# A change to a kernel

A Trainium2 kernel in raw Bass. Each change is traced through the code before it is run; then its result is given, and at the end why.

## The inputs

From the reference program:

~~~python
kernel_name = 'mk_vit_tower_d1_tok_img768_r4_2c705b'
~~~

The reference program's inputs, by name, type and shape:

~~~text
x: float32 [32, 3, 96, 96]
L0_tok_W1: float32 [768, 768]
L0_tok_b1: float32 [768]
L0_tok_W2: float32 [768, 192]
L0_tok_b2: float32 [192]
L0_attn_W_qkv: float32 [192, 4608]
L0_attn_b_qkv: float32 [4608]
L0_attn_W_proj: float32 [1536, 192]
L0_attn_b_proj: float32 [192]
L0_ffn_gate_weight: float32 [16, 192]
L0_ffn_Wg: float32 [16, 768, 192]
L0_ffn_Wu: float32 [16, 768, 192]
L0_ffn_Wd: float32 [16, 192, 768]
L0_ffn_Ws_g: float32 [384, 192]
L0_ffn_Ws_u: float32 [384, 192]
L0_ffn_Ws_d: float32 [192, 384]
~~~

## The kernel

This version passes the check below. Parts that the changes do not touch are left out, as marked.

~~~python
from contextlib import ExitStack
import concourse.bass as bass
import concourse.mybir as mybir
F32 = mybir.dt.float32
BF16 = mybir.dt.bfloat16
U32 = mybir.dt.uint32
ACT = mybir.ActivationFunctionType
ALU = mybir.AluOpType
AX = mybir.AxisListType
IMAGES, SEQ, D = 32, 36, 192
N = IMAGES * SEQ
PATCH = 16
IN_DIM = 3 * PATCH * PATCH
HID = 768
HEADS = 8
QKV = HEADS * D
E, F_EXP, TOP_K, F_SH = 16, 768, 2, 384
CAP = N * TOP_K // E
EPS = 1e-5
G = 288
NG = N // G
T = 96
NT = G // T
KI = IN_DIM // 128
KH = HID // 128
DM, DR = 128, D - 128
PAIR = 72
BP = 4
NB = G // 9 // BP
BW = BP * PAIR
NQK = 24
HC = CAP // 2
KF = F_EXP // 128
KS = F_SH // 128
ROUNDS = CAP // 8
LN_LINKS = 13
ds = bass.ds
def wait(eng, sem, value):
    if not isinstance(value, int) or value > 0:
        eng.wait_ge(sem, value)
class Chain:
    def __init__(self, eng, sem, start=0):
        self.eng, self.sem, self.n, self.off = eng, sem, start, 0
# ... lines 44 to 47 left out
    def loop(self, turn, per):
        self.n, self.per, self.off = 0, per, turn * per
    def end(self):
        assert self.n == self.per, (self.n, self.per)
def layer_norm(dve, link, src, ln, turn, s_var, s_std, xtok_free, s_xtok, spare):
    dve.memset(spare, 0.0)
    for t in range(NT):
        dve.bn_stats(ln["stats"][:, t, :], src(t)).then_inc(ln["s_stat"], 1)
    dve.wait_ge(ln["s_stat"], turn * NT + NT)
    dve.memset(spare, 0.0)
    for t in range(NT - 1):
        dve.bn_aggr(ln["mv"][:, t, :], ln["stats"][:, t, :])
    link(dve.bn_aggr(ln["mv"][:, NT - 1, :], ln["stats"][:, NT - 1, :]))
    ve, std, rs, rt = ln["ve"], ln["std"], ln["rs"], ln["rt"]
    dve.tensor_scalar(ve[:, :], ln["mv"][:, :, 1], EPS, None, ALU.add).then_inc(s_var, 1)
    dve.wait_ge(s_std, turn + 1)
    link(dve.reciprocal(rs[:, :], std[:, :]))
    link(dve.tensor_tensor(rt[:, :], rs[:, :], rs[:, :], ALU.mult))
    link(dve.tensor_tensor(rt[:, :], rt[:, :], ve[:, :], ALU.mult))
    link(dve.tensor_scalar(rt[:, :], rt[:, :], -0.5, 1.5, ALU.mult, ALU.add))
    link(dve.tensor_tensor(rs[:, :], rs[:, :], rt[:, :], ALU.mult))
    xtok_free()
    for t in range(NT):
        ins = dve.tensor_scalar(ln["xtok"][:, t, :], src(t), ln["mv"][:, t, 0:1], rs[:, t:t + 1],
                                ALU.subtract, ALU.mult)
        ins.then_inc(s_xtok, 1)
LN_LINKS = 6
def vit_moe_kernel(nc, xT, W1, b1, W2, b2, Wqk, bqk, Wv, bv, Wp, bp, blocks, gateT, Wgu, Wd, Wsgu, Wsd, out):
    with ExitStack() as ctx:
        def sb(name, shape, dt=F32):
            return ctx.enter_context(nc.sbuf_tensor(name, shape, dt))
        def sem(name):
            return ctx.enter_context(nc.semaphore(name))
        out_rows = out.rearrange("a b c -> (a b) c")
        v_dram = nc.dram_tensor("v_scratch", [N, QKV], F32, kind="Internal").ap()
        x3_dram = nc.dram_tensor("x3_scratch", [N, D], F32, kind="Internal").ap()
        ident = sb("ident", [128, 128])
        h_all = sb("h_all", [T, NG * NT, D])
        x2Tm = sb("x2Tm", [DM, N])
        x2Tr = sb("x2Tr", [DR, N])
        x3Tm = sb("x3Tm", [DM, N])
        x3Tr = sb("x3Tr", [DR, N])
# ... lines 90 to 94 left out
              "xtok": sb("xtok", [T, NT, D])}
        xtok, ve, std = ln["xtok"], ln["ve"], ln["std"]
        wqkm = sb("wqkm", [DM, NQK, 128])
        wqkr = sb("wqkr", [DR, NQK, 128])
        bqks = sb("bqks", [128, NQK])
# ... lines 100 to 103 left out
        B = [ctx.enter_context(nc.psum_tensor(f"bank{i}", [128, 512], F32)) for i in range(6)]
        ps67 = ctx.enter_context(nc.psum_tensor("bank67", [128, 1024], F32))
# ... lines 106 to 108 left out
        with ExitStack() as st:
            def sb(name, shape, dt=F32):
                return st.enter_context(nc.sbuf_tensor(name, shape, dt))
            def sem(name):
                return st.enter_context(nc.semaphore(name))
# ... lines 114 to 147 left out
            def _(sp):
                for g in range(NG):
                    sp.dma_start(xs[:, g, :, :], xT[g]).then_inc(s_x[g], 16)
                    if g == 0:
                        for m in range(KH):
                            sp.dma_start(w1[:, m, :, :], W1[m]).then_inc(s_w1[m], 16)
                        sp.dma_start(b1s[:, :], b1).then_inc(s_small, 16)
                        sp.dma_start(b2s[:, :], b2.partition_broadcast(T)).then_inc(s_small, 16)
                        sp.dma_start(bvs[:, :], bv.partition_broadcast(T)).then_inc(s_small, 16)
                        sp.dma_start(w2[:, :, :], W2).then_inc(s_w2v, 16)
                        sp.dma_start(wvm[:, :], Wv[0:DM, :]).then_inc(s_w2v, 16)
                        sp.dma_start(wvr[:, :], Wv[DM:D, :]).then_inc(s_w2v, 16)
                sp.dma_start(wqkm[:, :, :], Wqk[0:DM]).then_inc(s_watt, 16)
                sp.dma_start(wqkr[:, :, :], Wqk[DM:D]).then_inc(s_watt, 16)
                sp.dma_start(bqks[:, :], bqk).then_inc(s_watt, 16)
                sp.dma_start(wpm[:, :, :], Wp[0:DM]).then_inc(s_watt, 16)
                sp.dma_start(wpr[:, :, :], Wp[DM:D]).then_inc(s_watt, 16)
                sp.dma_start(bps[:, :], bp.partition_broadcast(T)).then_inc(s_watt, 16)
                sp.dma_start(blk[:, :], blocks).then_inc(s_watt, 16)
                with sp.Fori(0, NG) as g:
                    for t in range(NT):
                        sp.wait_ge(s_vsb, g * 9 + 3 * t + 3)
                        sp.dma_start(v_dram[ds(g * G + t * T, T), :], vtok[:, t, :]).then_inc(s_vout[t], 16)
                for t in range(NT):
                    sp.wait_ge(s_vout[t], 16 * NG)
                sp.wait_ge(s_watt, 7 * 16)
            @block.gpsimd
            def _(pool):
                pool.memset(pspare[:, :], 0.0)
                pool.memset(ident[:, :], 0.0).then_inc(s_id, 1)
                pool.wait_ge(s_id, 1)
                pool.affine_select(out=ident[:, :], in_=ident[:, :], compare_op=ALU.not_equal, fill=1.0, base=0,
                                   pattern=[[-1, 128]], channel_multiplier=1).then_inc(s_id, 1)
            @block.tensor
            def _(pe):
                def tok1(g):
                    for m in range(KH):
                        if isinstance(g, int) and g == 0:
                            pe.wait_ge(s_w1[m], 16)
                        wait(pe, s_hT, g * KH + m - 1)
                        for k in range(KI):
                            x = xs[:, ds(g, 1), k, :].rearrange("p a b -> p (a b)")
                            ins = pe.matmul(B[m % 2][:, 0:G], w1[:, m, k, :], x, start=(k == 0), stop=(k == KI - 1))
                        ins.then_inc(s_tok1, 1)
                def tok2(g):
                    pe.wait_ge(s_hT, g * KH + KH)
                    wait(pe, s_hsum, g)
                    for t in range(NT):
                        for k in range(KH):
                            ins = pe.matmul(tok_ps[:, t, :], hT[:, k, t * T:(t + 1) * T], w2[:, k, :],
                                            start=(k == 0), stop=(k == KH - 1))
                    ins.then_inc(s_tok2, 1)
                def turn_and_v(g):
                    pe.wait_ge(s_xtok, g * NT + NT)
                    wait(pe, s_x2a, g * 2)
                    wait(pe, s_x2d, g * 2)
                    for t in range(NT):
                        pe.transpose(B[2][:, t * T:(t + 1) * T], xtok[:, t, 0:DM], ident[0:T, 0:T])
                    for t in range(NT):
                        ins = pe.transpose(B[3][0:DR, t * T:(t + 1) * T], xtok[:, t, DM:D], ident[0:T, 0:T])
                    ins.then_inc(s_x2ps, 1)
                    pe.wait_ge(s_x2a, g * 2 + 1)
                    pe.wait_ge(s_x2d, g * 2 + 1)
                    for t in range(NT):
                        for c in range(3):
                            i = 3 * t + c
                            wait(pe, s_vsb, g * 9 + (i - 1 if i else 0))
                            o = B[4 + i % 2][0:T, :]
                            cs = slice(c * 512, (c + 1) * 512)
                            pe.matmul(o, x2gm[:, t * T:(t + 1) * T], wvm[:, cs], start=True, stop=False)
                            pe.matmul(o, x2gr[:, t * T:(t + 1) * T], wvr[:, cs],
                                      start=False, stop=True).then_inc(s_v, 1)
                pe.wait_ge(s_x[0], 16)
                tok1(0)
                pe.wait_ge(s_w2v, 48)
                pe.wait_ge(s_id, 2)
                for g in range(1, NG):
                    pe.wait_ge(s_x[g], 16)
                tok2(0)
                tok1(1)
                turn_and_v(0)
                with pe.Fori(1, NG - 1) as g:
                    tok2(g)
                    tok1(g + 1)
                    turn_and_v(g)
                tok2(NG - 1)
                turn_and_v(NG - 1)
            @block.scalar
            def _(act):
                def hidden(g, m):
                    act.wait_ge(s_tok1, g * KH + m + 1)
                    act.activation(hT[:, m, :], B[m % 2][:, 0:G], ACT.Relu, bias=b1s[:, m:m + 1]).then_inc(s_hT, 1)
                def root(g):
                    act.wait_ge(s_var, g + 1)
                    act.activation(std[:, :], ve[:, :], ACT.Sqrt).then_inc(s_std, 1)
                def turned(g):
                    act.wait_ge(s_x2ps, g + 1)
                    act.activation(x2gm[:, :], B[2][:, 0:G], ACT.Copy).then_inc(s_x2a, 1)
                    act.activation(x2Tm[:, ds(g * G, G)], B[2][:, 0:G], ACT.Copy).then_inc(s_x2a, 1)
                act.wait_ge(s_small, 48)
                for m in range(KH):
                    hidden(0, m)
                with act.Fori(0, NG - 1) as g:
                    hidden(g + 1, 0)
                    root(g)
                    for m in range(1, KH):
                        hidden(g + 1, m)
                    turned(g)
                root(NG - 1)
                turned(NG - 1)
            @block.vector
            def _(dve):
                link = Chain(dve, s_dve)
                dve.wait_ge(s_small, 48)
                def group(g):
                    link.loop(g, LN_LINKS + 1)
                    dve.wait_ge(s_tok2, g + 1)
                    dve.tensor_tensor(hsum[:, :, :], tok_ps, b2s[:, None, :].broadcast_to([T, NT, D]),
                                      ALU.add).then_inc(s_hsum, 1)
                    dve.wait_ge(s_hsum, g + 1)
                    link(dve.tensor_scalar(h_all[:, ds(g * NT, NT), :], hsum[:, :, :], 0.0, None, ALU.max))
                    def xtok_free():
                        wait(dve, s_x2ps, g)
                    layer_norm(dve, link, lambda t: h_all[:, ds(g * NT + t, 1), :].rearrange("p a d -> p (a d)"),
                               ln, g, s_var, s_std, xtok_free, s_xtok, spare)
                    dve.wait_ge(s_x2ps, g + 1)
                    dve.tensor_copy(x2gr[:, :], B[3][0:DR, 0:G]).then_inc(s_x2d, 1)
                    dve.tensor_copy(x2Tr[:, ds(g * G, G)], B[3][0:DR, 0:G]).then_inc(s_x2d, 1)
                    for t in range(NT):
                        wait(dve, s_vout[t], g * 16)
                        for c in range(3):
                            i = 3 * t + c
                            cs = slice(c * 512, (c + 1) * 512)
                            dve.wait_ge(s_v, g * 9 + i + 1)
                            dve.tensor_tensor(vtok[:, t, cs], B[4 + i % 2][0:T, :], bvs[:, cs],
                                              ALU.add).then_inc(s_vsb, 1)
                    link.end()
                group(0)
                with dve.Fori(1, NG) as g:
                    group(g)
        with ExitStack() as st:
            def sb(name, shape, dt=F32):
                return st.enter_context(nc.sbuf_tensor(name, shape, dt))
            def sem(name):
                return st.enter_context(nc.semaphore(name))
            qm = sb("qm", [DM, G, HEADS])
            qr = sb("qr", [DR, G, HEADS])
            km = sb("km", [DM, G, HEADS])
            kr = sb("kr", [DR, G, HEADS])
            vp = sb("vp", [PAIR, NB * BP, D])
            om = sb("om", [DM, G, HEADS])
            orr = sb("orr", [DR, G, HEADS])
            pr = sb("pr", [PAIR, 2, BP, PAIR])
            pt = sb("pt", [PAIR, 2, BW])
            mx = sb("mx", [PAIR, 2, BP])
            sm = sb("sm", [PAIR, 2, BP])
            ri = sb("ri", [PAIR, 2, BP])
            blkb = sb("blkb", [2, 2 * PAIR], BF16)
            s_blk = sem("s_blk")
            s_qk = sem("s_qk")
            s_qka = sem("s_qka")
            s_qkd = sem("s_qkd")
            s_vin = sem("s_vin")
            s_e = sem("s_e")
            s_max = sem("s_max")
            s_sub = sem("s_sub")
            s_exp = sem("s_exp")
            s_sum = sem("s_sum")
            s_rec = sem("s_rec")
            s_prob = sem("s_prob")
            s_at = sem("s_at")
            s_atsb = sem("s_atsb")
            s_o = sem("s_o")
            s_oa = sem("s_oa")
            s_od = sem("s_od")
            s_proj = sem("s_proj")
            s_hsum = sem("s_hsum2")
            s_var = sem("s_var2")
            s_std = sem("s_std2")
            s_xtok = sem("s_xtok2")
            s_x3out = sem("s_x3out")
            s_dve = sem("s_dve2")
            ln["s_stat"] = sem("s_stat2")
            block = st.enter_context(nc.Block())
            RING = NQK + 2
            HALF = RING // 2
            def items(g):
                return g * RING - 2 if not isinstance(g, int) or g > 0 else 0
            def halves(g):
                return g * HALF - 1 if not isinstance(g, int) or g > 0 else 0
            @block.sync
            def _(sp):
                def group(g):
                    wait(sp, s_o, g * NB)
                    sp.dma_start(vp[:, :, :], v_dram[ds(g * G, G), :].rearrange(
                        "(n t) (j d) -> (t j) n d", t=9, j=HEADS)).then_inc(s_vin, 16)
                    sp.wait_ge(s_xtok, g * NT + NT)
                    for t in range(NT):
                        sp.dma_start(x3_dram[ds(g * G + t * T, T), :], xtok[:, t, :]).then_inc(s_x3out, 16)
                group(0)
                with sp.Fori(1, NG) as g:
                    group(g)
                sp.wait_ge(s_x3out, 16 * NT * NG)
            @block.tensor
            def _(pe):
                def ring_free(g, i):
                    done = i // 2
                    if isinstance(g, int) and halves(g) + done == 0:
                        return
                    pe.wait_ge(s_qka if i % 2 == 0 else s_qkd, halves(g) + done)
                def x3_turn(g, at):
                    pe.wait_ge(s_xtok, g * NT + NT)
                    ring_free(g + 1, at)
                    ring_free(g + 1, at + 1)
                    for t in range(NT):
                        ins = pe.transpose(B[0][:, t * T:(t + 1) * T], xtok[:, t, 0:DM], ident[0:T, 0:T])
                    ins.then_inc(s_qk, 1)
                    for t in range(NT):
                        ins = pe.transpose(B[1][0:DR, t * T:(t + 1) * T], xtok[:, t, DM:D], ident[0:T, 0:T])
                    ins.then_inc(s_qk, 1)
                def scores(g, b):
                    if not isinstance(g, int) or g or b >= 2:
                        pe.wait_ge(s_sub, g * NB + b - 1)
                    for p in range(BP):
                        o = B[2 + b % 2][0:PAIR, p * PAIR:(p + 1) * PAIR]
                        ts = slice((b * BP + p) * 9, (b * BP + p + 1) * 9)
                        pe.matmul(o, blkb[:, 0:PAIR], blkb[:, PAIR:2 * PAIR], start=True, stop=False)
                        pe.matmul(o, qm[:, ts, :].rearrange("p t j -> p (t j)"),
                                  km[:, ts, :].rearrange("p t j -> p (t j)"), start=False, stop=False)
                        ins = pe.matmul(o, qr[:, ts, :].rearrange("p t j -> p (t j)"),
                                        kr[:, ts, :].rearrange("p t j -> p (t j)"), start=False, stop=True)
                    ins.then_inc(s_e, 1)
                def turn_probs(g, b):
                    pe.wait_ge(s_prob, g * NB + b + 1)
                    if not isinstance(g, int) or g or b >= 2:
                        pe.wait_ge(s_atsb, g * NB + b - 1)
                    for p in range(BP):
                        ins = pe.transpose(B[4 + b % 2][0:PAIR, p * PAIR:(p + 1) * PAIR], pr[:, b % 2, p, :],
                                           ident[0:PAIR, 0:PAIR])
                    ins.then_inc(s_at, 1)
                def weigh(g, b):
                    pe.wait_ge(s_atsb, g * NB + b + 1)
                    if not isinstance(g, int) or g or b:
                        pe.wait_ge(s_oa, g * NB + b)
                        pe.wait_ge(s_od, g * NB + b)
                    for p in range(BP):
                        cs = slice(p * PAIR, (p + 1) * PAIR)
                        pe.matmul(B[6][:, cs], vp[:, b * BP + p, 0:DM], pt[:, b % 2, cs], start=True, stop=True)
                        ins = pe.matmul(B[7][0:DR, cs], vp[:, b * BP + p, DM:D], pt[:, b % 2, cs],
                                        start=True, stop=True)
                    ins.then_inc(s_o, 1)
                def group(g):
                    first = isinstance(g, int)
                    for i in range(NQK):
                        ring_free(g, i)
                        pe.matmul(B[i % 2][:, 0:G], wqkm[:, i, :], x2Tm[:, ds(g * G, G)], start=True, stop=False)
                        pe.matmul(B[i % 2][:, 0:G], wqkr[:, i, :], x2Tr[:, ds(g * G, G)],
                                  start=False, stop=True).then_inc(s_qk, 1)
                    if not first:
                        x3_turn(g - 1, NQK)
                    pe.wait_ge(s_qka, halves(g) + NQK // 2)
                    pe.wait_ge(s_qkd, halves(g) + NQK // 2)
                    pe.wait_ge(s_vin, g * 16 + 16)
                    scores(g, 0)
                    scores(g, 1)
                    for b in range(NB + 1):
                        if b + 2 < NB:
                            scores(g, b + 2)
                        if b < NB:
                            turn_probs(g, b)
                        if b >= 1:
                            weigh(g, b - 1)
                    pe.wait_ge(s_oa, g * NB + NB)
                    pe.wait_ge(s_od, g * NB + NB)
                    for t in range(NT):
                        for j in range(HEADS):
                            pe.matmul(tok_ps[:, t, :], om[:, t * T:(t + 1) * T, j], wpm[:, j, :],
                                      start=(j == 0), stop=False)
                            ins = pe.matmul(tok_ps[:, t, :], orr[:, t * T:(t + 1) * T, j], wpr[:, j, :],
                                            start=False, stop=(j == HEADS - 1))
                    ins.then_inc(s_proj, 1)
                pe.wait_ge(s_watt, 7 * 16)
                pe.wait_ge(s_blk, 1)
# ... lines 431 to 435 left out
            def ring_item(eng, g, i, evac):
                eng.wait_ge(s_qk, items(g) + i + 1)
                m, r = (qm, qr) if i < NQK // 2 else (km, kr)
                p, w = (i % 12) // 3, i % 3
                wait(eng, s_e, g * NB)
                if w < 2:
                    return evac(m[:, :, 2 * p + w], B[i % 2][:, 0:G], bqks[:, i:i + 1])
                evac(r[:, :, 2 * p], B[i % 2][0:DR, 0:G], bqks[0:DR, i:i + 1])
                return evac(r[:, :, 2 * p + 1], B[i % 2][DR:128, 0:G], bqks[DR:128, i:i + 1])
            @block.scalar
            def _(act):
                def evac(o, i, bias):
                    return act.activation(o, i, ACT.Identity, bias=bias)
                def root(g):
                    act.wait_ge(s_var, g + 1)
                    act.activation(std[:, :], ve[:, :], ACT.Sqrt).then_inc(s_std, 1)
                def x3_main(g, at):
                    act.wait_ge(s_qk, items(g + 1) + at + 1)
                    act.activation(x3Tm[:, ds(g * G, G)], B[0][:, 0:G], ACT.Copy).then_inc(s_qka, 1)
                def group(g):
                    for i in range(0, NQK, 2):
                        ring_item(act, g, i, evac).then_inc(s_qka, 1)
                    if not isinstance(g, int):
                        x3_main(g - 1, NQK)
                    for s in range(NB + 2):
                        if s < NB:
                            act.wait_ge(s_sub, g * NB + s + 1)
                            act.activation(pr[:, s % 2, :, :], pr[:, s % 2, :, :], ACT.Exp).then_inc(s_exp, 1)
                        if 1 <= s <= NB:
                            b = s - 1
                            act.wait_ge(s_at, g * NB + b + 1)
                            if not isinstance(g, int) or b >= 2:
                                act.wait_ge(s_o, g * NB + b - 1)
                            act.activation(pt[:, b % 2, :], B[4 + b % 2][0:PAIR, 0:BW], ACT.Copy).then_inc(s_atsb, 1)
                        if s >= 2:
                            b = s - 2
                            act.wait_ge(s_o, g * NB + b + 1)
                            if not isinstance(g, int):
                                act.wait_ge(s_proj, g)
                            act.activation(om[:, b * 36:(b + 1) * 36, :].rearrange("p t j -> p (t j)"),
                                           B[6][:, 0:BW], ACT.Copy, scale=float(D) ** -0.5).then_inc(s_oa, 1)
                    root(g)
                group(0)
                with act.Fori(1, NG) as g:
                    group(g)
                x3_main(NG - 1, 0)
            @block.gpsimd
            def _(pool):
                with pool.Fori(0, NG) as g:
                    for b in range(NB):
                        pool.wait_ge(s_rec, g * NB + b + 1)
                        pool.tensor_tensor(pr[:, b % 2, :, :], pr[:, b % 2, :, :],
                                           ri[:, b % 2, :].unsqueeze(2).broadcast_to([PAIR, BP, PAIR]),
                                           ALU.mult).then_inc(s_prob, 1)
            @block.vector
            def _(dve):
                link = Chain(dve, s_dve)
                def evac(o, i, bias):
                    return dve.tensor_scalar(o, i, bias, None, ALU.add)
                def x3_rest(g, at):
                    dve.wait_ge(s_qk, items(g + 1) + at + 2)
                    dve.tensor_copy(x3Tr[:, ds(g * G, G)], B[1][0:DR, 0:G]).then_inc(s_qkd, 1)
                def group(g):
                    for i in range(1, NQK, 2):
                        ring_item(dve, g, i, evac).then_inc(s_qkd, 1)
                    if not isinstance(g, int):
                        x3_rest(g - 1, NQK)
                    for s in range(NB + 2):
                        if s < NB:
                            sc = B[2 + s % 2][0:PAIR, 0:BW].rearrange("p (n k) -> p n k", n=BP)
                            dve.wait_ge(s_e, g * NB + s + 1)
                            dve.tensor_reduce(mx[:, s % 2, :], sc, AX.X, ALU.max).then_inc(s_max, 1)
                            dve.wait_ge(s_max, g * NB + s + 1)
                            if not isinstance(g, int) or s >= 2:
                                dve.wait_ge(s_at, g * NB + s - 1)
                            dve.tensor_tensor(pr[:, s % 2, :, :], sc,
                                              mx[:, s % 2, :].unsqueeze(2).broadcast_to([PAIR, BP, PAIR]),
                                              ALU.subtract).then_inc(s_sub, 1)
                        if 1 <= s <= NB:
                            b = s - 1
                            dve.wait_ge(s_exp, g * NB + b + 1)
                            dve.tensor_reduce(sm[:, b % 2, :], pr[:, b % 2, :, :], AX.X, ALU.add).then_inc(s_sum, 1)
                            dve.wait_ge(s_sum, g * NB + b + 1)
                            if not isinstance(g, int) or b >= 2:
                                dve.wait_ge(s_prob, g * NB + b - 1)
                            dve.reciprocal(ri[:, b % 2, :], sm[:, b % 2, :]).then_inc(s_rec, 1)
                        if s >= 2:
                            b = s - 2
                            dve.wait_ge(s_o, g * NB + b + 1)
                            if not isinstance(g, int):
                                dve.wait_ge(s_proj, g)
                            dve.tensor_scalar(orr[:, b * 36:(b + 1) * 36, :].rearrange("p t j -> p (t j)"),
                                              B[7][0:DR, 0:BW], float(D) ** -0.5, None,
                                              ALU.mult).then_inc(s_od, 1)
                    link.loop(g, LN_LINKS + 1)
                    dve.wait_ge(s_proj, g + 1)
                    dve.tensor_tensor(hsum[:, :, :], tok_ps, bps[:, None, :].broadcast_to([T, NT, D]),
                                      ALU.add).then_inc(s_hsum, 1)
                    dve.wait_ge(s_hsum, g + 1)
                    hg = h_all[:, ds(g * NT, NT), :]
                    link(dve.tensor_tensor(hg, hg, hsum[:, :, :], ALU.add))
                    def xtok_free():
                        if not isinstance(g, int):
                            dve.wait_ge(s_qk, items(g) + RING)
                            dve.wait_ge(s_x3out, g * NT * 16)
                    layer_norm(dve, link, lambda t: h_all[:, ds(g * NT + t, 1), :].rearrange("p a d -> p (a d)"),
                               ln, g, s_var, s_std, xtok_free, s_xtok, spare)
                    link.end()
                dve.tensor_copy(blkb[:, :], blk[:, :]).then_inc(s_blk, 1)
                group(0)
                with dve.Fori(1, NG) as g:
                    group(g)
                x3_rest(NG - 1, 0)
        with ExitStack() as st:
            def sb(name, shape, dt=F32):
                return st.enter_context(nc.sbuf_tensor(name, shape, dt))
            def sem(name):
                return st.enter_context(nc.semaphore(name))
            gm = sb("gm", [DM, E])
# ... lines 555 to 562 left out
            sc = sb("sc", [E, N])
# ... lines 564 to 605 left out
            ITEMS = KF // 2
            @block.sync
            def _(sp):
                sp.dma_start(gm[:, :], gateT[0:DM, :]).then_inc(s_ws, 16)
                sp.dma_start(gr[:, :], gateT[DM:D, :]).then_inc(s_ws, 16)
                sp.dma_start(wsm[:, :], Wsgu[0:DM, :]).then_inc(s_ws, 16)
                sp.dma_start(wsr[:, :], Wsgu[DM:D, :]).then_inc(s_ws, 16)
                sp.dma_start(wsd[:, :, :], Wsd).then_inc(s_ws, 16)
                def load(e, u):
                    sp.dma_start(wgm[u][:, :], Wgu[ds(e, 1), 0:DM, :].rearrange("a p f -> (a p) f")).then_inc(s_we[u], 16)
                    sp.dma_start(wgr[u][:, :], Wgu[ds(e, 1), DM:D, :].rearrange("a p f -> (a p) f")).then_inc(s_we[u], 16)
                    sp.dma_start(wd[u][:, :, :], Wd[ds(e, 1)].rearrange("a p k d -> (a p) k d")).then_inc(s_we[u], 16)
                load(0, 0)
                load(1, 1)
                with sp.Fori(0, NG) as g:
                    sp.wait_ge(s_ysh, g + 1)
                    for t in range(NT):
                        sp.dma_start(out_rows[ds(g * G + t * T, T), :], ysh[:, t, :]).then_inc(s_init, 16)
                with sp.Fori(1, E // 2) as i:
                    for u in range(2):
                        sp.wait_ge(s_y, 2 * i + u - 1)
                        load(2 * i + u, u)
            @block.tensor
            def _(pe):
# ... lines 630 to 664 left out
                def expert(i, u):
# ... lines 666 to 677 left out
                    for n in range(ITEMS):
                        r = (ITEMS * u + n) % 2
                        wait(pe, s_act, e * ITEMS + (n - 1 if n else 0))
                        for w in range(2):
                            for m in range(2):
# ... lines 683 to 687 left out
                    pe.wait_ge(s_act, e * ITEMS + ITEMS)
                    pe.wait_ge(s_ys, 2 * e - 2) if not isinstance(e, int) or e >= 2 else None
                    for h in range(2):
                        for k in range(KF):
# ... lines 692 to 700 left out
            def _(act):
                act.wait_ge(s_rps, 1)
                for c in range(3):
                    act.activation(sc[:, c * 384:(c + 1) * 384], B[5 + c][0:E, 0:384], ACT.Sigmoid).then_inc(s_sc, 1)
                def shared(g):
                    for m in range(KS):
                        i = g * KS + m
                        act.wait_ge(s_sg, i + 1)
                        wait(act, s_sa, i)
                        act.activation(sgate[:, 0, :], B[0][:, 0:G], ACT.Silu)
                        act.activation(sup[:, 0, :], B[1][:, 0:G], ACT.Copy).then_inc(s_sga, 1)
                    act.wait_ge(s_sd, g + 1)
                    wait(act, s_init, g * NT * 16)
                    wait(act, s_ysh, g)
                    for t in range(NT):
                        act.activation(ysh[:, t, :], B[2 + t][0:T, 0:D], ACT.Copy).then_inc(s_sda, 1)
                shared(0)
                with act.Fori(1, NG) as g:
                    shared(g)
                def expert(i, u):
                    e = 2 * i + u
                    act.wait_ge(s_xgt, e + 1)
                    act.activation(xgm[u][:, :], B[5][:, 0:CAP], ACT.Copy).then_inc(s_xga, 1)
                    for n in range(ITEMS):
                        r = (ITEMS * u + n) % 2
                        act.wait_ge(s_gu, e * ITEMS + n + 1)
                        act.activation(sl[:, r, :, :], B[r][:, 0:2 * CAP].rearrange("p (m c) -> p m c", m=2),
                                       ACT.Silu).then_inc(s_silu, 1)
                with act.Fori(0, E // 2) as i:
                    expert(i, 0)
                    expert(i, 1)
            @block.gpsimd
            def _(pool):
                def shared(g):
                    for m in range(KS):
                        pool.wait_ge(s_sga, g * KS + m + 1)
                        wait(pool, s_sd, g)
                        pool.tensor_tensor(sa[:, m, :], sgate[:, 0, :], sup[:, 0, :], ALU.mult).then_inc(s_sa, 1)
                    pool.wait_ge(s_sda, g * NT + NT)
                    pool.tensor_tensor(ysh[:, :, :], ysh[:, :, :], h_all[:, ds(g * NT, NT), :],
                                       ALU.add).then_inc(s_ysh, 1)
                shared(0)
                with pool.Fori(1, NG) as g:
                    shared(g)
                pool.wait_ge(s_idx, 2)
                def carry_wait(n):
                    wait(pool, s_carry, n)
                    pool.tensor_tensor(pspare[:, 0:1], pspare[:, 1:2], pspare[:, 1:2], ALU.mult).then_inc(s_carry, 1)
                def gather(e, i, u):
                    pool.wait_ge(s_xgt, e - 1) if not isinstance(e, int) or e >= 2 else None
                    pool.tensor_copy(idc[:, u, :], idx[:, :, ds(e, 1)].rearrange("p h a -> p (h a)")).then_inc(s_idc, 1)
                    pool.wait_ge(s_idc, e + 1)
                    carry_wait(2 * e - 1)
                    for h in range(2):
                        pool.indirect_dma_start(xg[u][:, h, :], None, x3_dram,
                                                bass.IndirectOffsetOnAxis(ap=idc[:, u, h:h + 1], axis=0)
                                                ).then_inc(s_gath[u], 16)
                def scatter(e, u, n):
                    pool.wait_ge(s_ys, 2 * e + 2)
                    wait(pool, s_scat, e * 32)
                    carry_wait(n)
                    for h in range(2):
                        pool.indirect_dma_start(out_rows, bass.IndirectOffsetOnAxis(ap=idc[:, u, h:h + 1], axis=0),
                                                ys[u][:, h, :], None, compute_op=ALU.add).then_inc(s_scat, 16)
                pool.wait_ge(s_init, NG * NT * 16)
                gather(0, 0, 0)
                gather(1, 0, 1)
                def turn(i):
                    for u in range(2):
                        scatter(2 * i + u, u, 4 * i + 2 * u + 2)
                        pool.wait_ge(s_scat, (2 * i + u) * 32 + 32)
                        gather(2 * i + 2 + u, i + 1, u)
                turn(0)
                with pool.Fori(1, E // 2 - 1) as i:
                    turn(i)
                scatter(E - 2, 0, 2 * E - 2)
                scatter(E - 1, 1, 2 * E - 1)
                pool.wait_ge(s_scat, E * 32)
            @block.vector
            def _(dve):
                dve.wait_ge(s_sc, 3)
                for r in range(ROUNDS):
                    rs8 = slice(8 * r, 8 * r + 8)
                    dve.max(tops[:, rs8], sc[:, :]).then_inc(s_top, 1)
                    dve.wait_ge(s_top, 3 * r + 1)
                    dve.max_index(topi[:, rs8], tops[:, rs8], sc[:, :]).then_inc(s_top, 1)
                    dve.wait_ge(s_top, 3 * r + 2)
                    dve.match_replace(sc[:, :], tops[:, rs8], sc[:, :], -1.0).then_inc(s_top, 1)
                    dve.wait_ge(s_top, 3 * r + 3)
                dve.tensor_copy(topf[:, :], topi[:, :]).then_inc(s_top, 1)
                dve.wait_ge(s_topT, 1)
                dve.tensor_copy(idx[:, :, :], B[5][0:HC, 0:2 * E].rearrange("p (h e) -> p h e", h=2)).then_inc(s_idx, 1)
                dve.tensor_copy(scr[:, :, :], B[5][0:HC, 2 * E:4 * E].rearrange("p (h e) -> p h e", h=2)).then_inc(s_idx, 1)
                dve.wait_ge(s_idx, 2)
                def expert(i, u):
                    e = 2 * i + u
                    dve.wait_ge(s_xgt, e + 1)
                    dve.tensor_copy(xgr[u][:, :], B[4][0:DR, 0:CAP]).then_inc(s_xgd, 1)
                    for n in range(ITEMS):
                        r = (ITEMS * u + n) % 2
                        dve.wait_ge(s_silu, e * ITEMS + n + 1)
                        dve.tensor_tensor(aT[u][:, 2 * n:2 * n + 2, :],
                                          B[2 + r][:, 0:2 * CAP].rearrange("p (m c) -> p m c", m=2),
                                          sl[:, r, :, :], ALU.mult).then_inc(s_act, 1)
                    dve.wait_ge(s_y, e + 1)
                    dve.wait_ge(s_scat, 32 * (e - 1)) if not isinstance(e, int) or e >= 2 else None
                    for h in range(2):
                        dve.tensor_scalar(ys[u][:, h, :], B[6 + u][0:HC, h * 256:h * 256 + D],
                                          scr[:, h, ds(e, 1)], None, ALU.mult).then_inc(s_ys, 1)
                expert(0, 0)
                expert(0, 1)
                with dve.Fori(1, E // 2) as i:
                    expert(i, 0)
                    expert(i, 1)
def kernel(**inputs):
# ... lines 816 to 851 left out
    for name, v in arrays.items():
        v = _np.ascontiguousarray(v)
        feed[f"in_{name}"] = v
        args.append(nc.dram_tensor(f"in_{name}", v.shape, _mybir.dt.from_np(v.dtype), kind="ExternalInput").ap())
    args.append(nc.dram_tensor("out_0", (IMAGES, SEQ, D), _mybir.dt.float32, kind="ExternalOutput").ap())
# ... lines 857 to 860 left out
~~~

## The check

Each version is built for the chip and then run in the instruction-level simulator with its race detector on. The run must end, and the outputs must be finite and agree with the reference within bounds. A version can fail by a data race, a semaphore race, a deadlock, NaN or inf, wrong values, a read of memory that it has not written, or a refusal by the build. The simulator fills memory that was never written with NaN and refuses most reads of bytes that still belong to an earlier tile. The race detector takes semaphore waits and drains, with what follows from them, as order. Queue order serves between TensorE's matmuls and transposes, except in the row-tile case below; on another engine it does not order a compute instruction's write after an earlier compute instruction's read, whatever the distance. It also counts as data races, when nothing orders them, two engines on one PSUM bank and 32-partition quadrant, reads included; two matmuls from different row tiles of one tiling mode into one bank and quadrant; and two Pool instructions in which different Q7 cores both read or both write the same 16 partitions, the cores being counted from each operand's start partition. A wait on an engine's compute instruction covers its earlier compute instructions. Most reads of SBUF or PSUM bytes last written under another tensor's name are refused, padding included.

## Change 1, to the kernel above

~~~diff
--- before.py
+++ after.py
@@ -72,6 +72,13 @@
                                 ALU.subtract, ALU.mult)
         ins.then_inc(s_xtok, 1)
 LN_LINKS = 6
+OWNER = "AAAAAAAADADDADDADDADDADD" + "AD"
+RING = len(OWNER)
+RING_BANKS = [0, 1, 4, 5]
+SCORE_BANKS = [2, 3, 0, 1]
+AHEAD = 3
+def owned(who, i):
+    return OWNER[:i].count(who)
 def vit_moe_kernel(nc, xT, W1, b1, W2, b2, Wqk, bqk, Wv, bv, Wp, bp, blocks, gateT, Wgu, Wd, Wsgu, Wsd, out):
     with ExitStack() as ctx:
         def sb(name, shape, dt=F32):
@@ -297,11 +304,11 @@
             vp = sb("vp", [PAIR, NB * BP, D])
             om = sb("om", [DM, G, HEADS])
             orr = sb("orr", [DR, G, HEADS])
-            pr = sb("pr", [PAIR, 2, BP, PAIR])
+            pr = sb("pr", [PAIR, 4, BP, PAIR])
             pt = sb("pt", [PAIR, 2, BW])
-            mx = sb("mx", [PAIR, 2, BP])
-            sm = sb("sm", [PAIR, 2, BP])
-            ri = sb("ri", [PAIR, 2, BP])
+            mx = sb("mx", [PAIR, 4, BP])
+            sm = sb("sm", [PAIR, 4, BP])
+            ri = sb("ri", [PAIR, 4, BP])
             blkb = sb("blkb", [2, 2 * PAIR], BF16)
             s_blk = sem("s_blk")
             s_qk = sem("s_qk")
@@ -319,7 +326,6 @@
             s_atsb = sem("s_atsb")
             s_o = sem("s_o")
             s_oa = sem("s_oa")
-            s_od = sem("s_od")
             s_proj = sem("s_proj")
             s_hsum = sem("s_hsum2")
             s_var = sem("s_var2")
@@ -329,12 +335,13 @@
             s_dve = sem("s_dve2")
             ln["s_stat"] = sem("s_stat2")
             block = st.enter_context(nc.Block())
-            RING = NQK + 2
-            HALF = RING // 2
             def items(g):
                 return g * RING - 2 if not isinstance(g, int) or g > 0 else 0
-            def halves(g):
-                return g * HALF - 1 if not isinstance(g, int) or g > 0 else 0
+            def evacuated(who, g, i):
+                before = g * owned(who, RING) - 1 if not isinstance(g, int) or g > 0 else 0
+                return before + owned(who, i)
+            def bank(i):
+                return B[RING_BANKS[i % 4]]
             @block.sync
             def _(sp):
                 def group(g):
@@ -351,25 +358,24 @@
             @block.tensor
             def _(pe):
                 def ring_free(g, i):
-                    done = i // 2
-                    if isinstance(g, int) and halves(g) + done == 0:
-                        return
-                    pe.wait_ge(s_qka if i % 2 == 0 else s_qkd, halves(g) + done)
+                    if i >= 4:
+                        who = OWNER[i - 4]
+                        pe.wait_ge(s_qka if who == "A" else s_qkd, evacuated(who, g, i - 3))
                 def x3_turn(g, at):
                     pe.wait_ge(s_xtok, g * NT + NT)
                     ring_free(g + 1, at)
                     ring_free(g + 1, at + 1)
                     for t in range(NT):
-                        ins = pe.transpose(B[0][:, t * T:(t + 1) * T], xtok[:, t, 0:DM], ident[0:T, 0:T])
+                        ins = pe.transpose(bank(at)[:, t * T:(t + 1) * T], xtok[:, t, 0:DM], ident[0:T, 0:T])
                     ins.then_inc(s_qk, 1)
                     for t in range(NT):
-                        ins = pe.transpose(B[1][0:DR, t * T:(t + 1) * T], xtok[:, t, DM:D], ident[0:T, 0:T])
+                        ins = pe.transpose(bank(at + 1)[0:DR, t * T:(t + 1) * T], xtok[:, t, DM:D], ident[0:T, 0:T])
                     ins.then_inc(s_qk, 1)
                 def scores(g, b):
-                    if not isinstance(g, int) or g or b >= 2:
-                        pe.wait_ge(s_sub, g * NB + b - 1)
+                    if b >= 4:
+                        pe.wait_ge(s_sub, g * NB + b - 3)
                     for p in range(BP):
-                        o = B[2 + b % 2][0:PAIR, p * PAIR:(p + 1) * PAIR]
+                        o = B[SCORE_BANKS[b % 4]][0:PAIR, p * PAIR:(p + 1) * PAIR]
                         ts = slice((b * BP + p) * 9, (b * BP + p + 1) * 9)
                         pe.matmul(o, blkb[:, 0:PAIR], blkb[:, PAIR:2 * PAIR], start=True, stop=False)
                         pe.matmul(o, qm[:, ts, :].rearrange("p t j -> p (t j)"),
@@ -382,14 +388,13 @@
                     if not isinstance(g, int) or g or b >= 2:
                         pe.wait_ge(s_atsb, g * NB + b - 1)
                     for p in range(BP):
-                        ins = pe.transpose(B[4 + b % 2][0:PAIR, p * PAIR:(p + 1) * PAIR], pr[:, b % 2, p, :],
+                        ins = pe.transpose(B[4 + b % 2][0:PAIR, p * PAIR:(p + 1) * PAIR], pr[:, b % 4, p, :],
                                            ident[0:PAIR, 0:PAIR])
                     ins.then_inc(s_at, 1)
                 def weigh(g, b):
                     pe.wait_ge(s_atsb, g * NB + b + 1)
                     if not isinstance(g, int) or g or b:
                         pe.wait_ge(s_oa, g * NB + b)
-                        pe.wait_ge(s_od, g * NB + b)
                     for p in range(BP):
                         cs = slice(p * PAIR, (p + 1) * PAIR)
                         pe.matmul(B[6][:, cs], vp[:, b * BP + p, 0:DM], pt[:, b % 2, cs], start=True, stop=True)
@@ -400,25 +405,25 @@
                     first = isinstance(g, int)
                     for i in range(NQK):
                         ring_free(g, i)
-                        pe.matmul(B[i % 2][:, 0:G], wqkm[:, i, :], x2Tm[:, ds(g * G, G)], start=True, stop=False)
-                        pe.matmul(B[i % 2][:, 0:G], wqkr[:, i, :], x2Tr[:, ds(g * G, G)],
+                        pe.matmul(bank(i)[:, 0:G], wqkm[:, i, :], x2Tm[:, ds(g * G, G)], start=True, stop=False)
+                        pe.matmul(bank(i)[:, 0:G], wqkr[:, i, :], x2Tr[:, ds(g * G, G)],
                                   start=False, stop=True).then_inc(s_qk, 1)
                     if not first:
                         x3_turn(g - 1, NQK)
-                    pe.wait_ge(s_qka, halves(g) + NQK // 2)
-                    pe.wait_ge(s_qkd, halves(g) + NQK // 2)
+                    last = NQK if first else RING
+                    pe.wait_ge(s_qka, evacuated("A", g, last))
+                    pe.wait_ge(s_qkd, evacuated("D", g, last))
                     pe.wait_ge(s_vin, g * 16 + 16)
-                    scores(g, 0)
-                    scores(g, 1)
+                    for b in range(AHEAD):
+                        scores(g, b)
                     for b in range(NB + 1):
-                        if b + 2 < NB:
-                            scores(g, b + 2)
+                        if b + AHEAD < NB:
+                            scores(g, b + AHEAD)
                         if b < NB:
                             turn_probs(g, b)
                         if b >= 1:
                             weigh(g, b - 1)
                     pe.wait_ge(s_oa, g * NB + NB)
-                    pe.wait_ge(s_od, g * NB + NB)
                     for t in range(NT):
                         for j in range(HEADS):
                             pe.matmul(tok_ps[:, t, :], om[:, t * T:(t + 1) * T, j], wpm[:, j, :],
@@ -439,9 +444,9 @@
                 p, w = (i % 12) // 3, i % 3
                 wait(eng, s_e, g * NB)
                 if w < 2:
-                    return evac(m[:, :, 2 * p + w], B[i % 2][:, 0:G], bqks[:, i:i + 1])
-                evac(r[:, :, 2 * p], B[i % 2][0:DR, 0:G], bqks[0:DR, i:i + 1])
-                return evac(r[:, :, 2 * p + 1], B[i % 2][DR:128, 0:G], bqks[DR:128, i:i + 1])
+                    return evac(m[:, :, 2 * p + w], bank(i)[:, 0:G], bqks[:, i:i + 1])
+                evac(r[:, :, 2 * p], bank(i)[0:DR, 0:G], bqks[0:DR, i:i + 1])
+                return evac(r[:, :, 2 * p + 1], bank(i)[DR:128, 0:G], bqks[DR:128, i:i + 1])
             @block.scalar
             def _(act):
                 def evac(o, i, bias):
@@ -451,16 +456,19 @@
                     act.activation(std[:, :], ve[:, :], ACT.Sqrt).then_inc(s_std, 1)
                 def x3_main(g, at):
                     act.wait_ge(s_qk, items(g + 1) + at + 1)
-                    act.activation(x3Tm[:, ds(g * G, G)], B[0][:, 0:G], ACT.Copy).then_inc(s_qka, 1)
+                    act.activation(x3Tm[:, ds(g * G, G)], bank(at)[:, 0:G], ACT.Copy).then_inc(s_qka, 1)
                 def group(g):
-                    for i in range(0, NQK, 2):
-                        ring_item(act, g, i, evac).then_inc(s_qka, 1)
+                    for i in range(NQK):
+                        if OWNER[i] == "A":
+                            ring_item(act, g, i, evac).then_inc(s_qka, 1)
+                        if i == 3 and not isinstance(g, int):
+                            root(g - 1)
                     if not isinstance(g, int):
                         x3_main(g - 1, NQK)
                     for s in range(NB + 2):
                         if s < NB:
                             act.wait_ge(s_sub, g * NB + s + 1)
-                            act.activation(pr[:, s % 2, :, :], pr[:, s % 2, :, :], ACT.Exp).then_inc(s_exp, 1)
+                            act.activation(pr[:, s % 4, :, :], pr[:, s % 4, :, :], ACT.Exp).then_inc(s_exp, 1)
                         if 1 <= s <= NB:
                             b = s - 1
                             act.wait_ge(s_at, g * NB + b + 1)
@@ -473,19 +481,21 @@
                             if not isinstance(g, int):
                                 act.wait_ge(s_proj, g)
                             act.activation(om[:, b * 36:(b + 1) * 36, :].rearrange("p t j -> p (t j)"),
-                                           B[6][:, 0:BW], ACT.Copy, scale=float(D) ** -0.5).then_inc(s_oa, 1)
-                    root(g)
+                                           B[6][:, 0:BW], ACT.Copy, scale=float(D) ** -0.5)
+                            act.activation(orr[:, b * 36:(b + 1) * 36, :].rearrange("p t j -> p (t j)"),
+                                           B[7][0:DR, 0:BW], ACT.Copy, scale=float(D) ** -0.5).then_inc(s_oa, 1)
                 group(0)
                 with act.Fori(1, NG) as g:
                     group(g)
+                root(NG - 1)
                 x3_main(NG - 1, 0)
             @block.gpsimd
             def _(pool):
                 with pool.Fori(0, NG) as g:
                     for b in range(NB):
                         pool.wait_ge(s_rec, g * NB + b + 1)
-                        pool.tensor_tensor(pr[:, b % 2, :, :], pr[:, b % 2, :, :],
-                                           ri[:, b % 2, :].unsqueeze(2).broadcast_to([PAIR, BP, PAIR]),
+                        pool.tensor_tensor(pr[:, b % 4, :, :], pr[:, b % 4, :, :],
+                                           ri[:, b % 4, :].unsqueeze(2).broadcast_to([PAIR, BP, PAIR]),
                                            ALU.mult).then_inc(s_prob, 1)
             @block.vector
             def _(dve):
@@ -494,39 +504,8 @@
                     return dve.tensor_scalar(o, i, bias, None, ALU.add)
                 def x3_rest(g, at):
                     dve.wait_ge(s_qk, items(g + 1) + at + 2)
-                    dve.tensor_copy(x3Tr[:, ds(g * G, G)], B[1][0:DR, 0:G]).then_inc(s_qkd, 1)
-                def group(g):
-                    for i in range(1, NQK, 2):
-                        ring_item(dve, g, i, evac).then_inc(s_qkd, 1)
-                    if not isinstance(g, int):
-                        x3_rest(g - 1, NQK)
-                    for s in range(NB + 2):
-                        if s < NB:
-                            sc = B[2 + s % 2][0:PAIR, 0:BW].rearrange("p (n k) -> p n k", n=BP)
-                            dve.wait_ge(s_e, g * NB + s + 1)
-                            dve.tensor_reduce(mx[:, s % 2, :], sc, AX.X, ALU.max).then_inc(s_max, 1)
-                            dve.wait_ge(s_max, g * NB + s + 1)
-                            if not isinstance(g, int) or s >= 2:
-                                dve.wait_ge(s_at, g * NB + s - 1)
-                            dve.tensor_tensor(pr[:, s % 2, :, :], sc,
-                                              mx[:, s % 2, :].unsqueeze(2).broadcast_to([PAIR, BP, PAIR]),
-                                              ALU.subtract).then_inc(s_sub, 1)
-                        if 1 <= s <= NB:
-                            b = s - 1
-                            dve.wait_ge(s_exp, g * NB + b + 1)
-                            dve.tensor_reduce(sm[:, b % 2, :], pr[:, b % 2, :, :], AX.X, ALU.add).then_inc(s_sum, 1)
-                            dve.wait_ge(s_sum, g * NB + b + 1)
-                            if not isinstance(g, int) or b >= 2:
-                                dve.wait_ge(s_prob, g * NB + b - 1)
-                            dve.reciprocal(ri[:, b % 2, :], sm[:, b % 2, :]).then_inc(s_rec, 1)
-                        if s >= 2:
-                            b = s - 2
-                            dve.wait_ge(s_o, g * NB + b + 1)
-                            if not isinstance(g, int):
-                                dve.wait_ge(s_proj, g)
-                            dve.tensor_scalar(orr[:, b * 36:(b + 1) * 36, :].rearrange("p t j -> p (t j)"),
-                                              B[7][0:DR, 0:BW], float(D) ** -0.5, None,
-                                              ALU.mult).then_inc(s_od, 1)
+                    dve.tensor_copy(x3Tr[:, ds(g * G, G)], bank(at + 1)[0:DR, 0:G]).then_inc(s_qkd, 1)
+                def close(g):
                     link.loop(g, LN_LINKS + 1)
                     dve.wait_ge(s_proj, g + 1)
                     dve.tensor_tensor(hsum[:, :, :], tok_ps, bps[:, None, :].broadcast_to([T, NT, D]),
@@ -541,10 +520,37 @@
                     layer_norm(dve, link, lambda t: h_all[:, ds(g * NT + t, 1), :].rearrange("p a d -> p (a d)"),
                                ln, g, s_var, s_std, xtok_free, s_xtok, spare)
                     link.end()
+                def group(g):
+                    for i in range(NQK):
+                        if OWNER[i] == "D":
+                            ring_item(dve, g, i, evac).then_inc(s_qkd, 1)
+                    if not isinstance(g, int):
+                        x3_rest(g - 1, NQK)
+                    for s in range(NB + 1):
+                        if s < NB:
+                            sc = B[SCORE_BANKS[s % 4]][0:PAIR, 0:BW].rearrange("p (n k) -> p n k", n=BP)
+                            dve.wait_ge(s_e, g * NB + s + 1)
+                            dve.tensor_reduce(mx[:, s % 4, :], sc, AX.X, ALU.max).then_inc(s_max, 1)
+                            dve.wait_ge(s_max, g * NB + s + 1)
+                            if not isinstance(g, int) or s >= 4:
+                                dve.wait_ge(s_at, g * NB + s - 3)
+                            dve.tensor_tensor(pr[:, s % 4, :, :], sc,
+                                              mx[:, s % 4, :].unsqueeze(2).broadcast_to([PAIR, BP, PAIR]),
+                                              ALU.subtract).then_inc(s_sub, 1)
+                        if s >= 1:
+                            b = s - 1
+                            dve.wait_ge(s_exp, g * NB + b + 1)
+                            dve.tensor_reduce(sm[:, b % 4, :], pr[:, b % 4, :, :], AX.X, ALU.add).then_inc(s_sum, 1)
+                            dve.wait_ge(s_sum, g * NB + b + 1)
+                            if not isinstance(g, int) or b >= 4:
+                                dve.wait_ge(s_prob, g * NB + b - 3)
+                            dve.reciprocal(ri[:, b % 4, :], sm[:, b % 4, :]).then_inc(s_rec, 1)
                 dve.tensor_copy(blkb[:, :], blk[:, :]).then_inc(s_blk, 1)
                 group(0)
                 with dve.Fori(1, NG) as g:
+                    close(g - 1)
                     group(g)
+                close(NG - 1)
                 x3_rest(NG - 1, 0)
         with ExitStack() as st:
             def sb(name, shape, dt=F32):
~~~

### Trace

**Step 1. The diff, hunk by hunk.**
- Globals: `OWNER`, `RING`, `RING_BANKS`, `SCORE_BANKS`, `AHEAD = 3`, `owned`.
- `pr`, `mx`, `sm`, `ri` go from 2 slots to 4.
- `s_od` is removed; `halves` becomes `evacuated`; `bank(i)` is added.
- PE: `x3_turn` and `group` use banks 0, 1, 4, 5 and `scores` banks 2, 3, 0, 1; `ring_free` waits by `OWNER`, `turn_probs` reads slot `b % 4`, and `weigh` loses its `s_od` wait.
- `ring_item` uses `bank(i)`.
- ACT: items by `OWNER`, `root(g - 1)` after item 3, `orr` written by ACT, trailing `root(NG - 1)`.
- Pool: slot `b % 4`.
- DVE: the group's tail becomes `close(g)`, called as `close(g - 1)` in the loop and `close(NG - 1)` after it.

**Step 2. Counts.** NG = 4, NB = 8, NT = 3. The first 24 letters hold A at 0..7, 9, 12, 15, 18, 21, so 13, and D 11; over RING = 26 they are 14 and 12. Group 0 has no x3 items, so group 1 starts at A = 13, D = 11, and `g * owned(who, RING) - 1` gives 13 and 11. For g = 3 it gives 41 and 35, equal to 13+14+14 and 11+12+12. `items(1)` = 24 and `items(4)` = 102 match `s_qk`.

**Step 3. Ring banks.** Item 4 goes to B0 and waits for the owner of item 0 with count `owned("A", 1)` = 1. Item 13 waits on OWNER[9] = A, count 9. Item 24 waits on item 20 (D), item 25 on item 21 (A). Items 0..3 have no ring wait: their banks were last read by the score subtractions (B0, B1) and by ACT's copies to `pt` (B4, B5). The PE's `pe.wait_ge(s_oa, g * NB + NB)` at the previous group's end follows all of them through sub, exp, prob, at, atsb and o. Closed.

**Step 4. Scores.** Does b = 2 overwrite an unread ring item in B0? The waits `evacuated("A", g, last)` and `evacuated("D", g, last)` cover 24 items in group 0 and all 26 later. Block 4 returns to B2 and waits `s_sub >= g*8+1`; block 7 in B1 waits for g*8+4. These cover the readers.

**Step 5. Four slots.** `pr` slot s waits `s_at >= g*8+s-3`, so block s-4 has been transposed. `mx` at s = 4: sub 0 is covered by the earlier `s_exp` wait. `sm` at b = 4 was read by reciprocal 0; sub 5, issued just before, waited `s_at` 2, which implies rec 1. At b = 7 there is no new sub, but sub 7 waited `s_at` 4, which implies rec 3. `ri` waits `s_prob` at b-3. Every slot has its cover.

**Step 6. `orr` on ACT.** ACT may read PSUM and write SBUF. `s_oa` sits on the second activation, and a wait on it covers the `om` write. Reuse waits `s_proj`. `weigh` losing `s_od` is matched, since ACT now reads both B6 and B7.

**Step 7. Can the new order stall?** ACT in group g does items 0..3, which the PE issues without a wait, then `root(g-1)` waits `s_var >= g`. DVE is in `close(g-1)`, needing `s_proj >= g`, already given by group g-1. DVE in turn waits `s_std`, which root gives. Then `s_xtok` frees sync and `x3_turn`. In the block loop, turn 0 needs sub 0, exp 0, rec 0 and prob 0; DVE s = 4 needs `s_e` 5, issued after turn 0, and `scores(4)` needs `s_sub` 1. No cycle appears.

**Step 8. `tok_ps`.** Its definition is left out; `ps67` suggests B6 and B7. Could `weigh(g, 0)` overwrite it before `close(g-1)` reads it? `weigh` follows `s_atsb`, which follows DVE's sub of group g, issued after `dve.wait_ge(s_hsum, ...)` inside `close(g-1)`. Ordered.

**Step 9. `close` with its arguments.** The closure is unchanged:
`if not isinstance(g, int): dve.wait_ge(s_qk, items(g) + RING); dve.wait_ge(s_x3out, g * NT * 16)`.
Loop trip 1: `close(g - 1)` has a runtime value 0, waits `s_qk >= 24` (group 0's items, reachable) and `s_x3out >= 0`. Trip 2: value 1, waits 50 and 48. Trip 3: value 2, waits 76 and 96, covering the stores of groups 0 and 1. After the loop: `close(NG - 1)` is `close(3)`, a Python int, so both waits are skipped. In the kernel before, group 3 ran with a runtime g and waited 102 and 144.

**Step 10. Does anything else order them?** The `xtok` write of `close(3)` overwrites what group 2 left. Its readers are the PE's `x3_turn(2)` and sync's three stores `x3_dram[...] <- xtok[:, t, :]`. For the PE, `x3_rest(2, NQK)` in DVE's group 3 waits `s_qk >= items(3) + 26` = 102, so that reader is closed. For the stores, `s_x3out` is waited only in `xtok_free` (highest value 96) and at the end of sync's program, which DVE does not wait for inside the block. The needed count is 144.

**Step 11. Could `s_vin` stand in?** The group 3 load of `vp` is issued on sync after group 2's stores, and DVE follows `s_vin` = 64 through the PE. But the Trainium skill's DMA page says completion is not FIFO per issuing engine and that a DMA may use fewer of the 16 engines; the 96-partition stores can use 16, while `vp` has 72 partitions and cannot. So the load's completion says nothing about every store's read. The stores of group 2 and DVE's `tensor_scalar` into `ln["xtok"]` are unordered.

**Step 12. Remaining places.** `link.loop(3, 7)` takes an int turn; the Chain body is partly left out. The final `x3_turn`, in the left-out lines, needs no ring wait at items 0 and 1, as in step 3. `pr` grows by 2304 bytes, small beside the buffers.

**Step 13. Weighing.** The one fault found is the write of `xtok` in `close(NG - 1)` against group 2's stores to `x3_dram`. In time the stores are probably long finished, so values would come out right, but a detector that counts only waits should report it. No stall, NaN or build refusal is expected before it. The forecast is a data race; the residual doubt is whether the detector takes the later `vp` load as covering the stores.

Verdict before the run: it fails with a data race (chance of passing: 10 in 100).

### Result

The version failed with a data race.

~~~text
RaceCondition: Single-core race (core 0)
WRITE(xtok) without proper synchronization with prior op READ(xtok) that updates s_x3out to 112, but this WRITE only waited on s_x3out >= 96. The prior op is SDMA packets on HWDGE queue of SP (qSPDynamicHW) engines 0,1,2,3,4,5,6,7,8,9,10,11,12,13,14,15 (#44 on engine 0).
Prior Instruction I-820 :  SP DMACopy out=[dt.float32@x3_scratch_set:R[SP_tmp_818][[192, 96], [1, 192]], R64[SP_bcreg1_lo:SP_bcreg1_hi]] in=[dt.float32@xtok_set:[[576, 96], [1, 192]], R64[SP_bcreg1_lo:SP_bcreg1_hi]] queue=qSPDynamicHW mode=Copy oob_is_err=True cce_op=AluOpType.bypass single_packet=False ant_dge_precooked=True  update:S[s_x3out]+=16
Current Instruction I-2360 : DVE TensorScalarPtr wait:S[s_dve2]>=28 out=[dt.float32@xtok_set:[[576, 96], [1, 192]]] in=[dt.float32@h_all_set+1728:[[2304, 96], [1, 192]], dt.float32@mv_set:[[6, 96], [1, 1]], dt.float32@rs_set:[[3, 96], [1, 1]]] op0=AluOpType.subtract reverse0=False op1=AluOpType.mult reverse1=False apply_transpose=False is_tensor_scalar_addr=False is_scalar_tensor_tensor=False is_tensor_tensor_scan=False negate_second_output=False  update:S[s_xtok2]++1
~~~

## Trying a fix

Steps 9 and 10 found this. I-820 is group 2's t = 0 store (`s_x3out` 96 to 112); I-2360 is `close(3)`'s first `xtok` write (`h_all` +1728, `s_dve2` >= 28). The repair is to supply the skipped wait for 144, which only the guard in `xtok_free` suppresses.

~~~diff
--- before.py
+++ after.py
@@ -515,5 +515,5 @@
                     link(dve.tensor_tensor(hg, hg, hsum[:, :, :], ALU.add))
                     def xtok_free():
-                        if not isinstance(g, int):
+                        if not isinstance(g, int) or g > 0:
                             dve.wait_ge(s_qk, items(g) + RING)
                             dve.wait_ge(s_x3out, g * NT * 16)
~~~

With the int 3 the guard now emits waits for `s_qk` 102 and `s_x3out` 144, so all nine stores of groups 0 to 2 precede the write. Both counts are reachable: the PE turns group 2 during its group 3, and sync's last three stores need `s_xtok` 12, which comes later. The earlier trips are unchanged. What remains is a second race hidden behind this one, in the four-slot buffers, the ring banks or the left-out final turn; none is found, so a pass is likely. Chance of passing: 88 in 100.

The patched version passed the check.

The run confirms the restored waits: no race is reported, and all waits can be met; the patched version was not run on a chip. The patch cures the fault and gives up no part of the change. The `s_x3out` wait does the work, while the `s_qk` wait for 102 repeats one that `x3_rest(2, NQK)` already made. A wait for 144 on `s_x3out` just before `close(NG - 1)` would also serve.

## Why change 1 failed

The rule comes from the code: DVE may overwrite `xtok` only after the x3 stores that read it have signalled. In the kernel before change 1 the last group ran inside the `Fori` with a runtime g, so the guard let its waits through.

The Trainium skill's DMA page says that only the full semaphore count shows that the data landed. A chip therefore has the same hazard: a late store could write group 3's rows into group 2's part of `x3_dram`.

The trace in hindsight. The forecast was right, and steps 9 and 10 decided it. The recount agrees: A 13 and D 11 in 24 items, 14 and 12 in 26, `items(4)` = 102, waits 24/0, 50/48, 76/96, growth 2304 bytes. The doubt left in step 13 is settled, as step 11 argued: the `vp` load does not cover the stores, and the message lists engines 0 to 15 for the store, while 16 does not divide 72. The patched version passed, so no second fault that the check reports was hidden. The reading of `ps67` as `tok_ps` in step 8, the `Chain` body, and the final `x3_turn` in step 12 rest on left-out lines.

To carry over. When a loop body's tail is shifted by one trip and its last call moves outside the loop, re-evaluate each `isinstance(g, int)` guard for the new constant argument: a guard that meant "first group" may now also skip the last group's waits.
